# A change to a kernel

A Trainium2 kernel in raw Bass. Each change is traced through the code before it is run; then its result is given, and at the end why.

## The inputs

From the reference program:

~~~python
kernel_name = 'mk_xattn_ffn_d1_seqx_r8_5d8995'
~~~

The reference program's inputs, by name, type and shape:

~~~text
x: float32 [64, 64, 128]
ctx_1024: float32 [64, 64, 128]
mask_1xSxS2_bf1: bool [1, 64, 64]
L0_xattn_w_q: float32 [128, 128]
L0_xattn_w_k: float32 [128, 128]
L0_xattn_w_v: float32 [128, 128]
L0_xattn_w_p: float32 [128, 128]
L0_xattn_w_o: float32 [128, 128]
L0_xattn_b_u: float32 [16, 8]
L0_xattn_b_v: float32 [16, 8]
L0_ffn_Wg: float32 [128, 8]
L0_ffn_bg: float32 [8]
L0_ffn_W1: float32 [8, 128, 128]
L0_ffn_b1: float32 [8, 128]
L0_ffn_W2: float32 [8, 128, 128]
L0_ffn_b2: float32 [8, 128]
~~~

## The kernel

This version passes the check below. Parts that the changes do not touch are left out, as marked.

~~~python
from contextlib import ExitStack
import concourse.bass as bass
from concourse import mybir
F32 = mybir.dt.float32
BF16 = mybir.dt.bfloat16
U8 = mybir.dt.uint8
ALU = mybir.AluOpType
ACT = mybir.ActivationFunctionType
AX = mybir.AxisListType.X
B, T, D = 64, 64, 128
H, DK = 16, 8
HP = H // 2
E = 8
GB = 16
G = B // GB
GT = GB * T
HT = GT // 2
TT = HT // 128
NT = GT // 128
IH = 16
NM = H // 4
NQ = G * NM
NU = 2 * NQ
EPS = 1e-5
SCALE = float(DK) ** -0.5
NEG = 1e30
Q_PART = (0, 0, 0, 1, 1, 2)
K_PART = (0, 1, 2, 0, 1, 0)
NS = len(Q_PART)
RUNS_K = ((0, 3, 0, 1), (3, 2, 0, 1), (5, 1, 0, 1))
RUNS_Q = ((0, 3, 0, 0), (3, 2, 1, 0), (5, 1, 2, 0))
KC = NS * 2 * DK
KB = KC + 6
VW = DK + 1
def schedule():
    GAP = (0, None)
    def front(k):
        items = []
        for hf in range(2):
            items += [(0, ("load", k, hf)), (0, ("ln1", k, hf)), (9, ("cT", k, hf)), GAP, (9, ("xT", k, hf)),
                      (9, ("k", k, hf)), GAP, (9, ("q", k, hf)), (14, ("v", k, hf)), GAP]
        return items + [(0, ("stack", k))]
# ... lines 43 to 63 left out
    def fill(out, items, share):
        cost = 0
        while items and cost < share:
            c, item = items.pop(0)
            if item is None:
                break
            out.append(item)
            cost += c
    def worth(items):
        return sum(c for c, _ in items)
# ... lines 74 to 81 left out
    for g in range(G + 1):
# ... lines 83 to 88 left out
        for s in range(slots):
# ... lines 90 to 98 left out
            if half == 1:
                out.append(("rows", u))
        out += [item for _, item in ahead + behind if item]
    return out
MISC = ("xT", "cT", "q", "k", "v", "aT", "proj", "x2T", "gate", "ohT", "sel", "out")
def xattn_moe_kernel(nc, x, ctx_in, mask, w_q, w_k, w_v, w_p, w_o, b_u, b_v, Wg, bg, W1, b1, W2, b2,
# ... lines 105 to 110 left out
    q_dram = nc.dram_tensor("q_parts", (G, 3, D, GT), BF16, kind="Internal").ap()
    k_dram = nc.dram_tensor("k_parts", (G, 3, D, GT), BF16, kind="Internal").ap()
    p_dram = nc.dram_tensor("p_parts", (3, D, 128), BF16, kind="Internal").ap()
    c_dram = nc.dram_tensor("c_parts", (3, H, 128), BF16, kind="Internal").ap()
    ctx = ExitStack()
    with ctx:
        def sb(name, shape, dt=F32):
            return ctx.enter_context(nc.sbuf_tensor(name, shape, dt))
        def sem(name):
            return ctx.enter_context(nc.semaphore(name))
# ... lines 121 to 129 left out
        perm, pe_rev, shift_f = (picked[:, 1, 128 * i:128 * i + 128] for i in range(3))
        rev = picked[:, 2, 0:256].rearrange("p (a t) -> p a t", a=2)
        cst = picked[0:H, 3, 0:256].rearrange("p (a t) -> p a t", a=2)
        w1 = sb("w1", [128, E, 128])
        w2 = sb("w2", [128, E, 128])
        wg = sb("wg", [128, E])
        bg_row = sb("bg_row", [128, E])
        b_uv = sb("b_uv", [128, 2])
        b_perm = sb("b_perm", [128, 2])
        b12 = sb("b12", [E, 2, 128])
        mask_u = sb("mask_u", [128, 64], U8)
        mask_f = sb("mask_f", [128, 64])
        mask_neg = sb("mask_neg", [64, 2, 64], BF16)
        ident_h = sb("ident_h", [128, 128], BF16)
        shift_sel = sb("shift_sel", [128, 128], BF16)
        bias_diff = sb("bias_diff", [128, 1])
        bias_heads = sb("bias_heads", [128, H])
        any_key = sb("any_key", [128, 4])
        rev_part = sb("rev_part", [128, 3, 128], BF16)
        cst_part = sb("cst_part", [H, 3, 128], BF16)
        b12_rest = sb("b12_rest", [E, 2, 128])
        b12_part = sb("b12_part", [E, 2, 3, 128], BF16)
        b12_rows = sb("b12_rows", [3 * E, 2, 128], BF16)
        pos = sb("pos", [128, HP, 128], BF16)
        x_in = sb("x_in", [128, TT, D])
        c_in = sb("c_in", [128, TT, D])
        stats = sb("stats", [128, TT, 6])
        mv = sb("mv", [128, TT, 2])
        vare = sb("vare", [128, TT])
        rstd = sb("rstd", [128, TT])
        mhalf = sb("mhalf", [128, TT])
        xn = sb("xn", [128, TT, D])
        xT = sb("xT", [128, HT])
        cT = sb("cT", [128, HT])
        qf = sb("qf", [128, HT])
        kf = sb("kf", [128, HT])
        r1q = sb("r1q", [128, HT])
        r1k = sb("r1k", [128, HT])
        r1_of = {"q": r1q, "k": r1k}
        q_part = sb("q_part", [128, 3, GT], BF16)
        k_part = sb("k_part", [128, 3, GT], BF16)
        q_st = [sb(f"q_st{i}", [128, HP // 2, 2, GT], BF16) for i in range(3)]
        k_st = [sb(f"k_st{i}", [128, HP // 2, GT], BF16) for i in range(3)]
        val = [sb(f"val{i}", [128, GB, HP, 2 * VW]) for i in range(2)]
        colmax = sb("colmax", [128, 2, 32])
        rowmax = sb("rowmax", [128, 32])
        rowmax_h = sb("rowmax_h", [128, 32], BF16)
        shift_v = sb("shift_v", [128, 2, 32], BF16)
        shift_x = sb("shift_x", [128, 2, 2, 16, 32], BF16)
        prob = sb("prob", [128, 2, 2 * GB, T])
        att = sb("att", [128, NT, HP, 2 * VW])
        rden = sb("rden", [128, TT * H])
        att_n = sb("att_n", [128, 2, TT, D])
        x_res = sb("x_res", [128, TT, D])
        aT = sb("aT", [128, HT])
        x1 = sb("x1", [128, 2, TT, D])
        stats2 = sb("stats2", [128, TT, 6])
        mv2 = sb("mv2", [128, TT, 2])
        vare2 = sb("vare2", [128, TT])
        rstd2 = sb("rstd2", [128, TT])
        xn2 = sb("xn2", [128, TT, D])
        x2T = sb("x2T", [128, HT])
        logit = sb("logit", [128, TT, E])
        top = sb("top", [128, TT])
        first = sb("first", [128, TT])
        is_top = sb("is_top", [128, TT, E])
        key = sb("key", [128, TT, E])
        onehot = sb("onehot", [128, TT, 3, E])
        ohT = sb("ohT", [3 * E, HT], BF16)
        chosen = sb("chosen", [128, E, HT], BF16)
        hid = sb("hid", [128, HT])
        yT = sb("yT", [128, HT])
        ps = ctx.enter_context(nc.psum_tensor("ps", [128, 8, 512], F32))
        score = [[ps[:, 2 * p + ih, :] for ih in range(2)] for p in range(2)]
        row_ps = ps[:, 4, 0:64]
        pv_ps = ps[:, 4, 64:64 + NT * 4 * VW]
        ffn_ps = ps[:, 5, :]
        misc = [ps[:, 6, :], ps[:, 7, :]]
        names = """mhalf first_consts late_consts w_perm b_ps b_perm ones consts zeroed val_zeroed prep bias_heads rev ph_rev ph_cst rev_split cst_split bias_split p_out c_out pos_in bias_in
            x_in c_in stats mv vare rstd xn xT cT cT_used qf qh r1q qm ql kf kh r1k km kl q_out k_out q_in0 q_in1 q_in2 k_in0 k_in1 k_in2 v_in
            scored colmaxed rows rowmaxed rowmax_h shift_v shift_x shifted prob pv att
            rden attn_n aT x_res x1 stats2 mv2 vare2 rstd2 xn2 x2T logit top is_top key first onehot ohT
            chosen picked_v picked_p up down hid yT y_out stored0 stored1 full0 full1 free0 free1 ffn_full ffn_free proj_done
            xT_used q_done k_done gated hid_used yT_used aT_used""".split()
        S = {n: sem("s_" + n) for n in names}
        full = [S["full0"], S["full1"]]
        free = [S["free0"], S["free1"]]
        q_in = [S[f"q_in{i}"] for i in range(3)]
        k_in = [S[f"k_in{i}"] for i in range(3)]
        stored = [S["stored0"], S["stored1"]]
        N_CONST = 11
        def fill_wait(eng, item):
            n = turn[item] if isinstance(item, tuple) else item
            if n >= 2:
                eng.wait_ge(free[n % 2], n // 2)
            return misc[n % 2], full[n % 2]
        def read_wait(eng, item):
            n = turn[item] if isinstance(item, tuple) else item
            eng.wait_ge(full[n % 2], n // 2 + 1)
            return misc[n % 2], free[n % 2]
        def pick(eng, done, what, c, e, n):
            eng.wait_ge(S["chosen"], E * c + e + 1)
            if what == "up":
                eng.wait_ge(S["x2T"], c + 1)
                src = x2T
            else:
                eng.wait_ge(S["hid"], c + 1)
                src = hid
            if n >= 2:
                m = n - 2
                half, kind, i = m // E, (m // (E // 2)) % 2, m % (E // 2)
                eng.wait_ge(S[("up", "down")[kind]], E * half + 2 * i + e % 2 + 1)
            eng.tensor_tensor(picked[:, 2 * (e % 2) + n % 2, :], src[:], chosen[:, e, :], ALU.mult).then_inc(done, 1)
        block = ctx.enter_context(nc.Block())
        @block.sync
        def _(sp):
            for dst, src in ((ident[:], c_ident), (wq_in, w_q), (wk_in, w_k), (wv[:], w_v)):
                sp.dma_start(dst, src).then_inc(S["first_consts"], 16)
            sp.dma_start(x_in[:], x_t[0]).then_inc(S["x_in"], 16)
            sp.dma_start(c_in[:], c_t[0]).then_inc(S["c_in"], 16)
            for dst, src in ((small[:], c_small), (perm, c_perm),
                             (b_uv[:, 0:1], b_u.rearrange("h (d one) -> (h d) one", one=1)),
                             (b_uv[:, 1:2], b_v.rearrange("h (d one) -> (h d) one", one=1)),
                             (pe_rev, c_pe), (wp_in, w_p), (shift_f, c_shift),
                             (mask_u[0:64, :], mask[0]), (mask_u[64:128, :], mask[0]),
                             (b12[:, 0, :], b1), (b12[:, 1, :], b2)):
                sp.dma_start(dst, src).then_inc(S["consts"], 16)
            for i in range(3):
                sp.dma_start(q_st[i][KC:KB, :, :, :], c_ones.bitcast(BF16)).then_inc(S["ones"], 16)
            for item in steps:
                what, k = item[0], item[1]
                if what == "load":
                    c = 2 * k + item[2]
                    if c:
                        sp.wait_ge(S["xn"], c * TT)
                        sp.dma_start(x_in[:], x_t[c]).then_inc(S["x_in"], 16)
                        sp.wait_ge(S["cT"], c)
                        sp.dma_start(c_in[:], c_t[c]).then_inc(S["c_in"], 16)
                    if c == 1:
                        sp.wait_ge(S["rev_split"], 4)
                        sp.dma_start(p_dram.rearrange("s p t -> p s t"), rev_part[:]).then_inc(S["p_out"], 16)
                        sp.wait_ge(S["cst_split"], 4)
                        sp.dma_start(c_dram.rearrange("s h t -> h s t"), cst_part[:]).then_inc(S["c_out"], 16)
                        sp.wait_ge(S["bias_split"], 4)
                        for s in range(3):
                            sp.dma_start(b12_rows[s * E:(s + 1) * E, :, :], b12_part[:, :, s, :])\
                              .then_inc(S["bias_in"], 16)
                        sp.wait_ge(S["p_out"], 16)
                        for h2 in range(2):
                            for s, n_slot, part, step in RUNS_K:
                                r = (h2 * NS + s) * DK
                                for mh in range(2):
                                    src = p_dram[part:part + n_slot, 64 * mh + 32 * h2:64 * mh + 32 * h2 + 32]
                                    sp.dma_start(pos[r:r + n_slot * DK, 4 * mh:4 * mh + 4, :],
                                                 src.rearrange("s (d q) t -> s d q t", q=4))\
                                      .then_inc(S["pos_in"], 16)
                        sp.wait_ge(S["c_out"], 16)
                        sp.dma_start(pos[KC:KB, :, :], c_dram.rearrange("s (h2 q) t -> (s h2) q t", h2=2))\
                          .then_inc(S["pos_in"], 16)
                elif what == "stack":
                    sp.wait_ge(S["qh"], 2 * k + 2)
# ... lines 291 to 299 left out
                    if k == 0:
                        sp.wait_ge(S["zeroed"], 3)
                    for m in range(2):
                        n = 2 * k + m
                        if n >= 3:
                            sp.wait_ge(S["scored"], 2 * NM * (n - 2))
                        for h2 in range(2):
                            rows = slice(64 * m + 32 * h2, 64 * m + 32 * h2 + 32)
                            for s, n_slot, part, _ in RUNS_K:
                                r = (h2 * NS + s) * DK
                                src = k_dram[k, part:part + n_slot, rows]
                                sp.dma_start(k_st[n % 3][r:r + n_slot * DK, :, :],
                                             src.rearrange("s (d q) t -> s d q t", q=4)).then_inc(k_in[n % 3], 16)
                            for s, n_slot, part, _ in RUNS_Q:
                                r = (h2 * NS + s) * DK
                                src = q_dram[k, part:part + 1, rows].broadcast_to([n_slot, 32, GT])
                                sp.dma_start(q_st[n % 3][r:r + n_slot * DK, :, h2, :],
                                             src.rearrange("s (d q) t -> s d q t", q=4)).then_inc(q_in[n % 3], 16)
                    if k == 0:
                        for dst, src in ((wo[:], w_o), (wg[:], Wg), (bg_row[:], bg.partition_broadcast(128)),
                                         (w1[:], W1.rearrange("e d i -> d e i")),
                                         (w2[:], W2.rearrange("e i d -> i e d"))):
                            sp.dma_start(dst, src).then_inc(S["late_consts"], 16)
                elif what == "load_x1":
                    c = 2 * k + item[2]
# ... lines 325 to 334 left out
        def _(pool):
            pool.memset(mhalf[:], -0.5).then_inc(S["mhalf"], 1)
            def inverse_root(c, stat, variance, scaled, root, suffix):
                pool.wait_ge(S["mv" + suffix], TT * (c + 1))
                if c:
                    pool.wait_ge(S["rstd" + suffix], c)
                    pool.wait_ge(S["xn" + suffix], TT * c)
                pool.tensor_scalar(scaled[:], variance, EPS, None, ALU.add).then_inc(S["vare" + suffix], 1)
                pool.wait_ge(S["vare" + suffix], c + 1)
                if c == 0:
                    pool.wait_ge(S["mhalf"], 1)
                pool.tensor_tensor(root[:], scaled[:], mhalf[:], ALU.pow).then_inc(S["rstd" + suffix], 1)
            for item in steps:
                what, k = item[0], item[1]
# ... lines 349 to 378 left out
        def _(act):
            for item in steps:
                what, k = item[0], item[1]
                if what == "shift":
# ... lines 383 to 387 left out
                    for iq in range(2):
                        i = (2 * ih + iq) * IH
                        act.activation(prob[:, v % 2, :, i:i + IH], score[u % 2][iq].rearrange(
                            "p (hb i) -> p hb i", i=IH), ACT.Exp, scale=SCALE).then_inc(S["prob"], 1)
                    continue
                if what == "pv":
# ... lines 394 to 413 left out
                elif what in ("q", "k"):
                    bank, done = read_wait(act, item)
                    full_f, part = (qf, q_part) if what == "q" else (kf, k_part)
                    if c:
                        act.wait_ge(S["r1" + what], c)
                    func, args = (ACT.Identity, {"bias": b_perm[:, 0:1]}) if what == "q" else (ACT.Copy, {})
                    if what == "q" and c == 0:
                        act.wait_ge(S["b_perm"], 1)
                    act.activation(full_f[:], bank, func, **args).then_inc(S[what + "f"], 1)
                    if k and hf == 0:
# ... lines 424 to 427 left out
                elif what == "v" :
# ... lines 429 to 431 left out
                    if c == 0:
                        act.wait_ge(S["val_zeroed"], 6)
                    for bp in range(2):
                        for hpar in range(2):
                            dst = val[k % 2][64 * hpar:64 * hpar + 64, :, :, :].rearrange(
                                "p (n bp) h v -> p n bp h v", bp=2)[:, hf * TT:(hf + 1) * TT, bp, :,
                                                                    hpar * VW:hpar * VW + DK]
                            src = bank[64 * bp:64 * bp + 64, :].rearrange(
                                "p (n hpar h d) -> p n hpar h d", n=TT, hpar=2, d=DK)[:, :, hpar, :, :]
                            act.activation(dst, src, ACT.Copy).then_inc(S["v_in"], 1)
                    act.wait_ge(S["v_in"], 4 * (c + 1))
# ... lines 443 to 454 left out
                        act.wait_ge(S["picked_v"], E * (c - 1) + E // 2)
                        act.wait_ge(S["picked_p"], E * (c - 1) + E // 2)
                    act.activation(x2T[:], bank, ACT.Copy).then_inc(S["x2T"], 1)
                    act.wait_ge(S["x2T"], c + 1)
                    act.sem_inc(done, 1)
                elif what == "ohT":
                    bank, done = read_wait(act, item)
                    if c:
                        act.wait_ge(S["ffn_full"], 2 * c)
                    act.activation(ohT[:], bank[0:3 * E, :], ACT.Copy).then_inc(S["ohT"], 1)
                    act.wait_ge(S["ohT"], c + 1)
                    act.sem_inc(done, 1)
                elif what == "sel":
                    e = item[3]
                    bank, done = read_wait(act, item)
                    if c:
                        act.wait_ge(S["picked_p" if e % 2 else "picked_v"], E * (c - 1) + E // 2 + e // 2 + 1)
                    act.activation(chosen[:, e, :], bank, ACT.Copy).then_inc(S["chosen"], 1)
                    act.wait_ge(S["chosen"], E * c + e + 1)
                    act.sem_inc(done, 1)
                elif what == "gelu":
                    act.wait_ge(S["ffn_full"], 2 * c + 1)
                    if c:
                        act.wait_ge(S["picked_v"], E * c)
                        act.wait_ge(S["picked_p"], E * c)
                    act.activation(hid[:], ffn_ps, ACT.Gelu).then_inc(S["hid"], 1)
                elif what == "y":
                    act.wait_ge(S["ffn_full"], 2 * c + 2)
                    if c:
                        act.wait_ge(S["yT_used"], c)
                    act.activation(yT[:], ffn_ps, ACT.Copy).then_inc(S["yT"], 1)
        @block.vector
        def _(dve):
            dve.wait_ge(S["first_consts"], 16 * 4)
            def permute(dst, src):
                for hpar in range(2):
                    for mh in range(2):
                        o = dst[:, 64 * mh:64 * mh + 64].rearrange("k (r hpar ml) -> k hpar ml r", hpar=2, ml=2)
                        i = src[:, 64 * hpar + 32 * mh:64 * hpar + 32 * mh + 32].rearrange("k (ml r) -> k ml r", ml=2)
                        dve.tensor_copy(o[:, hpar, :, :], i).then_inc(S["w_perm"], 1)
            permute(wq, wq_in)
            permute(wk, wk_in)
            def setup():
                dve.wait_ge(S["consts"], 16 * N_CONST)
                permute(wp, wp_in)
                dve.wait_ge(S["b_ps"], 1)
                dve.tensor_copy(b_perm[:], score[0][0][:, 0:2]).then_inc(S["b_perm"], 1)
                dve.tensor_copy(ident_h[:], ident[:]).then_inc(S["prep"], 1)
                dve.tensor_copy(shift_sel[:], shift_f).then_inc(S["prep"], 1)
                dve.tensor_copy(mask_f[:], mask_u[:]).then_inc(S["prep"], 1)
                dve.wait_ge(S["b_perm"], 1)
                dve.tensor_tensor(bias_diff[:], b_perm[:, 1:2], b_perm[:, 0:1], ALU.subtract).then_inc(S["prep"], 1)
                dve.wait_ge(S["prep"], 4)
                dve.tensor_scalar(bias_heads[:], head_of, bias_diff[:, 0:1], None, ALU.mult)\
                   .then_inc(S["bias_heads"], 1)
                for h2 in range(2):
                    dve.tensor_scalar(mask_neg[:, h2, :], mask_f[0:64, :], 1.0, NEG, ALU.subtract, ALU.mult)\
                       .then_inc(S["prep"], 1)
                dve.tensor_reduce(any_key[:, 0:1], mask_f[:], AX, ALU.max).then_inc(S["prep"], 1)
                dve.wait_ge(S["prep"], 7)
                dve.reciprocal(any_key[:, 1:2], any_key[:, 0:1]).then_inc(S["prep"], 1)
                dve.wait_ge(S["prep"], 8)
                dve.tensor_tensor(any_key[:, 2:3], any_key[:, 0:1], any_key[:, 1:2], ALU.mult).then_inc(S["prep"], 1)
                dve.wait_ge(S["ph_rev"], 1)
                dve.tensor_copy(rev[:, 0, :], score[0][1][:, 0:128]).then_inc(S["rev"], 1)
                dve.wait_ge(S["rev"], 1)
                split(rev[:, 0, :], rev[:, 1, :], [rev_part[:, s, :] for s in range(3)], S["rev_split"], 0)
                dve.wait_ge(S["ph_cst"], 1)
                dve.tensor_copy(cst[:, 0, :], score[1][0][0:H, 0:128]).then_inc(S["rev"], 1)
                dve.wait_ge(S["rev"], 2)
                split(cst[:, 0, :], cst[:, 1, :], [cst_part[:, s, :] for s in range(3)], S["cst_split"], 0)
                split(b12[:], b12_rest[:], [b12_part[:, :, s, :] for s in range(3)], S["bias_split"], 0)
            def zeros():
                for i in range(3):
                    dve.memset(q_st[i][0:KC, :, :, :], 0.0).then_inc(S["zeroed"], 1)
                    if i < 2:
                        dve.memset(val[i][:], 0.0).then_inc(S["val_zeroed"], 1)
                        dve.wait_ge(S["val_zeroed"], 3 * i + 1)
                        for hpar in range(2):
                            dve.memset(val[i][64 * hpar:64 * hpar + 64, :, :, hpar * VW + DK], 1.0)\
                               .then_inc(S["val_zeroed"], 1)
            def split(whole, rest, parts, done, n):
                dve.tensor_copy(parts[0], whole).then_inc(done, 1)
                dve.wait_ge(done, n + 1)
                dve.tensor_tensor(rest, whole, parts[0], ALU.subtract).then_inc(done, 1)
                dve.wait_ge(done, n + 2)
                dve.tensor_copy(parts[1], rest).then_inc(done, 1)
                dve.wait_ge(done, n + 3)
                dve.tensor_tensor(parts[2], rest, parts[1], ALU.subtract).then_inc(done, 1)
            def norm_stats(c, tiles, stat, agg, suffix):
                if c:
                    dve.wait_ge(S["xn" + suffix], TT * c)
                    dve.wait_ge(S["rstd" + suffix], c)
                for t in range(TT):
                    dve.bn_stats(stat[:, t, :], tiles(t)).then_inc(S["stats" + suffix], 1)
                for t in range(TT):
                    dve.wait_ge(S["stats" + suffix], TT * c + t + 1)
                    dve.bn_aggr(agg[:, t, :], stat[:, t, :]).then_inc(S["mv" + suffix], 1)
            def norm_apply(c, tiles, agg, root, dst, suffix):
                dve.wait_ge(S["rstd" + suffix], c + 1)
                dve.wait_ge(S["mv" + suffix], TT * (c + 1))
                for t in range(TT):
                    dve.tensor_scalar(dst[:, t, :], tiles(t), agg[:, t, 0:1], root[:, t:t + 1],
                                      ALU.subtract, ALU.mult).then_inc(S["xn" + suffix], 1)
            for item in steps:
                what, k = item[0], item[1]
                if what == "setup":
                    setup()
                    continue
                if what == "zeros":
                    zeros()
                    continue
                if what == "scores":
                    u = k
                    if u >= 2:
                        dve.wait_ge(S["rows"], u - 1)
                    for ih in (item[2],):
                        dve.wait_ge(S["scored"], 2 * u + ih + 1)
                        dve.tensor_reduce(colmax[:, u % 2, ih * 16:(ih + 1) * 16],
                                          score[u % 2][ih].rearrange("p (b i) -> p b i", i=32), AX, ALU.max,
                                          apply_transpose=True).then_inc(S["colmaxed"], 1)
                    continue
                if what == "rows":
                    u = k
                    dve.wait_ge(S["rows"], u + 1)
                    if u:
                        dve.wait_ge(S["shift_v"], u)
                    dve.tensor_reduce(rowmax[:], row_ps.rearrange("p (jh i) -> p i jh", jh=2), AX, ALU.max)\
                       .then_inc(S["rowmaxed"], 1)
                    dve.wait_ge(S["rowmaxed"], u + 1)
                    dve.tensor_copy(rowmax_h[:], rowmax[:]).then_inc(S["rowmax_h"], 1)
                    dve.wait_ge(S["rowmax_h"], u + 1)
                    if u >= 2:
                        dve.wait_ge(S["shift_x"], 2 * (u - 1))
                    dve.scalar_tensor_tensor(shift_v[:, u % 2, :], rowmax_h[:], minus_lo, rowmax[:],
                                             ALU.mult, ALU.add).then_inc(S["shift_v"], 1)
                    continue
                if len(item) < 3 or what in ("load", "load_x1"):
                    continue
                hf = item[2]
                c = 2 * k + hf
                cols = slice(hf * HT, (hf + 1) * HT)
                if what == "ln1":
                    dve.wait_ge(S["x_in"], 16 * (c + 1))
                    norm_stats(c, lambda t: x_in[:, t, :], stats, mv, "")
                    if c:
                        dve.wait_ge(S["xT_used"], c)
                    norm_apply(c, lambda t: x_in[:, t, :], mv, rstd, xn, "")
                elif what in ("q", "k"):
                    full_f, part, rest = (qf, q_part, r1q) if what == "q" else (kf, k_part, r1k)
                    dve.wait_ge(S[what + "f"], c + 1)
# ... lines 606 to 613 left out
                elif what == "norm":
                    dve.wait_ge(S["att"], NM * (k + 1))
                    sums = att[:, hf * TT:(hf + 1) * TT, :, :].rearrange("p n h (hpar v) -> p (n h hpar) v", hpar=2)
                    if c:
                        dve.wait_ge(S["attn_n"], 2 * c)
                    dve.reciprocal(rden[:], sums[:, :, DK]).then_inc(S["rden"], 1)
                    dve.wait_ge(S["rden"], c + 1)
                    if c >= 2:
                        dve.wait_ge(S["aT_used"], c - 1)
                    for hpar in range(2):
                        dve.scalar_tensor_tensor(
                            att_n[:, hf, :, :].rearrange("p n (hpar h d) -> p n hpar h d", hpar=2, d=DK)[:, :, hpar, :, :],
                            att[:, hf * TT:(hf + 1) * TT, :, hpar * VW:hpar * VW + DK], any_key[:, 2:3],
                            rden[:].rearrange("p (n h hpar) -> p n h hpar", n=TT, hpar=2)[:, :, :, hpar]
                            .unsqueeze(3).broadcast_to([128, TT, HP, DK]), ALU.mult, ALU.mult)\
                           .then_inc(S["attn_n"], 1)
# ... lines 630 to 643 left out
                elif what == "gate":
# ... lines 645 to 647 left out
                    else:
                        dve.wait_ge(S["late_consts"], 16 * 5)
                    dve.tensor_tensor(logit[:], bank[:, 0:TT * E].rearrange("p (n e) -> p n e", e=E),
                                      bg_row[:].unsqueeze(1).broadcast_to([128, TT, E]), ALU.add)\
                       .then_inc(S["logit"], 1)
                    dve.wait_ge(S["logit"], c + 1)
                    dve.sem_inc(done, 1)
                    dve.tensor_reduce(top[:], logit[:], AX, ALU.max).then_inc(S["top"], 1)
                    dve.wait_ge(S["top"], c + 1)
                    dve.tensor_tensor(is_top[:], logit[:], top[:].unsqueeze(2).broadcast_to([128, TT, E]),
                                      ALU.is_equal).then_inc(S["is_top"], 1)
                    dve.wait_ge(S["is_top"], c + 1)
                    dve.tensor_tensor(key[:], is_top[:], order.unsqueeze(1).broadcast_to([128, TT, E]),
                                      ALU.mult).then_inc(S["key"], 1)
                    dve.wait_ge(S["key"], c + 1)
                    dve.tensor_reduce(first[:], key[:], AX, ALU.max).then_inc(S["first"], 1)
                    dve.wait_ge(S["first"], c + 1)
                    if c:
                        dve.wait_ge(S["ohT"], c)
                    for s in range(3):
                        last = dve.tensor_tensor(onehot[:, :, s, :], key[:],
                                                 first[:].unsqueeze(2).broadcast_to([128, TT, E]), ALU.is_equal)
                    last.then_inc(S["onehot"], 1)
                elif what == "pick" and item[4] % 2 == 0:
                    kind, e = item[3:]
                    pick(dve, S["picked_v"], kind, c, e, (E // 2) * (2 * c + (kind == "down")) + e // 2)
                elif what == "out":
                    bank, done = read_wait(dve, item)
                    dve.tensor_tensor(x1[:, hf, :, :], bank.rearrange("p (n d) -> p n d", d=D), x1[:, hf, :, :], ALU.add)\
                       .then_inc(S["y_out"], 1)
                    dve.wait_ge(S["y_out"], c + 1)
                    dve.sem_inc(done, 1)
        @block.tensor
        def _(pe):
            def setup():
                pe.wait_ge(S["consts"], 16 * N_CONST)
                pe.matmul(score[0][0][:, 0:2], perm, b_uv[:], start=True, stop=True).then_inc(S["b_ps"], 1)
                pe.wait_ge(S["w_perm"], 12)
                pe.matmul(score[0][1][:, 0:128], wp, pe_rev, start=True, stop=True).then_inc(S["ph_rev"], 1)
                pe.wait_ge(S["bias_heads"], 1)
                pe.wait_ge(S["rev"], 1)
                pe.matmul(score[1][0][0:H, 0:128], bias_heads[:], rev[:, 0, :], start=True, stop=True)\
                  .then_inc(S["ph_cst"], 1)
            def transposes(item, tiles, rows=128):
                bank, done = fill_wait(pe, item)
                for t in range(TT):
                    last = pe.transpose(bank[0:rows, t * 128:(t + 1) * 128], tiles(t), ident[:])
                return last, done
            def pv(v):
                g, m = divmod(v, NM)
                pe.wait_ge(S["prob"], 4 * (v + 1))
                pe.wait_ge(S["v_in"], 8 * (g + 1))
                pe.wait_ge(S["rowmaxed"], min(2 * v + 3, NU))
                if v:
                    pe.wait_ge(S["att"], v)
                for b in range(GB):
                    r = 64 * (b % 2)
                    for h2 in range(2):
                        at = ((b // 2) * 2 + h2) * 2 * VW
                        last = pe.matmul(pv_ps[r:r + 64, at:at + 2 * VW], prob[:, v % 2, h2 * GB + b, :],
                                         val[g % 2][:, b, 2 * m + h2, :], start=True, stop=True)
                last.then_inc(S["pv"], 1)
            for item in steps:
                what, k = item[0], item[1]
                if what == "setup":
                    setup()
                elif what == "scores":
                    u = k
                    v, ih = divmod(u, 2)
                    n, ml = divmod(v, NM // 2)
                    m = v % NM
                    if ih == 0 and ml == 0 and item[2] == 0:
                        pe.wait_ge(q_in[n % 3], 16 * 6 * (n // 3 + 1))
                        pe.wait_ge(k_in[n % 3], 16 * 6 * (n // 3 + 1))
                    if u == 0 and item[2] == 0:
                        pe.wait_ge(S["prep"], 7)
                        pe.wait_ge(S["rev"], 2)
                        pe.wait_ge(S["pos_in"], 16 * 13)
                        pe.wait_ge(S["ones"], 16 * 3)
                    if u >= 2:
                        pe.wait_ge(S["prob"], 2 * (u - 2) + item[2] + 1)
                    qs, ks = q_st[n % 3], k_st[n % 3]
                    for iq in (item[2],):
                        bank = score[u % 2][iq]
                        i0 = (2 * ih + iq) * IH
                        rows = [bank[64 * hpar:64 * hpar + 64, :].rearrange("p (h2 b i) -> p h2 b i", h2=2, b=GB)
                                for hpar in range(2)]
                        query = [qs[:, 2 * hpar + ml, :, :].rearrange("p h2 (b t) -> p h2 b t", b=GB)
                                 for hpar in range(2)]
                        for hpar in range(2):
                            for b in range(GB):
                                pe.matmul(rows[hpar][:, :, b, :], ks[0:KC, 2 * hpar + ml, b * T:(b + 1) * T],
                                          query[hpar][0:KC, :, b, i0:i0 + IH], start=(b == 0), stop=False,
                                          skip_group_check=True)
                        for hpar in range(2):
                            for i in range(IH):
                                t = T - 1 - i0 - i
                                pe.matmul(rows[hpar][:, :, :, i], pos[0:KB, 4 * (m // 2) + 2 * hpar + ml, t:t + T],
                                          query[hpar][0:KB, :, :, i0 + i], start=False, stop=False,
                                          skip_group_check=True)
                        pe.matmul(bank, mask_neg[:].rearrange("p a j -> p (a j)"),
                                  ident_h[0:64, i0:i0 + IH].unsqueeze(1).broadcast_to([64, 2 * GB, IH]),
                                  start=False, stop=True, skip_group_check=True).then_inc(S["scored"], 1)
                elif what == "rows":
                    u = k
                    pe.wait_ge(S["colmaxed"], 2 * (u + 1))
                    if u >= 3:
                        pe.wait_ge(S["att"], (u - 1) // 2)
                    for h2 in range(2):
                        r = slice(64 * h2, 64 * h2 + 64)
                        for part in range(2):
                            o = slice(64 * h2 + 32 * part, 64 * h2 + 32 * part + 32)
                            last = pe.matmul(row_ps[o, :], colmax[r, u % 2, :], ident[r, r], start=True, stop=True)
                    last.then_inc(S["rows"], 1)
                elif what == "pv":
                    pv(k)
                elif what == "shift":
                    u = k
                    pe.wait_ge(S["shift_x"], 2 * (u + 1))
                    for ih in range(2):
                        last = pe.matmul(score[u % 2][ih], shift_sel[:], shift_x[:, u % 2, ih, :, :], start=False,
                                         stop=True, skip_group_check=True)
                    last.then_inc(S["shifted"], 1)
                elif what in ("load", "load_x1", "stack", "ln1", "ln2", "norm", "zeros", "pick"):
                    pass
                else:
                    hf = item[2]
                    c = 2 * k + hf
                    if what == "xT":
                        pe.wait_ge(S["xn"], TT * (c + 1))
                        if c == 0:
                            pe.wait_ge(S["first_consts"], 16 * 4)
                        last, done = transposes(item, lambda t: xn[:, t, :])
                        last.then_inc(done, 1)
                        pe.wait_ge(done, turn[item] // 2 + 1)
                        pe.sem_inc(S["xT_used"], 1)
                    elif what == "cT":
                        pe.wait_ge(S["c_in"], 16 * (c + 1))
                        last, done = transposes(item, lambda t: c_in[:, t, :])
                        last.then_inc(done, 1)
                    elif what == "q":
                        bank, done = fill_wait(pe, item)
                        pe.wait_ge(S["xT"], c + 1)
                        if c == 0:
                            pe.wait_ge(S["w_perm"], 8)
                        pe.matmul(bank, wq[:], xT[:], start=True, stop=True).then_inc(done, 1)
                        pe.wait_ge(done, turn[item] // 2 + 1)
                        pe.sem_inc(S["q_done"], 1)
                    elif what == "k":
                        bank, done = fill_wait(pe, item)
                        pe.wait_ge(S["cT"], c + 1)
                        pe.matmul(bank, wk[:], cT[:], start=True, stop=True).then_inc(done, 1)
                    elif what == "v":
                        bank, done = fill_wait(pe, item)
                        for t in range(TT):
                            last = pe.matmul(bank[:, t * 128:(t + 1) * 128], cT[:, t * 128:(t + 1) * 128], wv[:],
                                             start=True, stop=True)
                        last.then_inc(done, 1)
                        pe.wait_ge(done, turn[item] // 2 + 1)
                        pe.sem_inc(S["cT_used"], 1)
                    elif what == "aT":
                        pe.wait_ge(S["attn_n"], 2 * (c + 1))
                        last, done = transposes(item, lambda t: att_n[:, hf, t, :])
                        last.then_inc(done, 1)
                        pe.wait_ge(done, turn[item] // 2 + 1)
                        pe.sem_inc(S["aT_used"], 1)
                    elif what == "proj":
                        bank, done = fill_wait(pe, item)
                        pe.wait_ge(S["aT"], c + 1)
                        if c == 0:
                            pe.wait_ge(S["late_consts"], 16 * 5)
                        for t in range(TT):
                            last = pe.matmul(bank[:, t * 128:(t + 1) * 128], aT[:, t * 128:(t + 1) * 128], wo[:],
# ... lines 821 to 846 left out
                    elif what in ("up", "down"):
# ... lines 848 to 855 left out
                        pe.matmul(ffn_ps, (w1 if what == "up" else w2)[:, e, :], picked[:, 2 * (e % 2) + n % 2, :],
                                  start=(e == 0), stop=False).then_inc(S[what], 1)
                    elif what in ("gelu", "y"):
                        if c == 0 and what == "gelu":
                            pe.wait_ge(S["bias_in"], 48)
                        pe.matmul(ffn_ps, b12_rows[:, 0 if what == "gelu" else 1, :], ohT[:], start=False, stop=True)\
                          .then_inc(S["ffn_full"], 1)
                    elif what == "out":
# ... lines 864 to 868 left out
def constants():
# ... lines 870 to 877 left out
    p = np.arange(128)
    mh, h2, d, hpar, ml = p // 64, p // 32 % 2, p // 4 % 8, p // 2 % 2, p % 2
    perm = np.zeros((128, 128), np.float32)
    perm[((hpar * 2 + mh) * 2 + ml) * 16 + h2 * 8 + d, p] = 1.0
    small[p, h2 * 8 + mh * 4 + hpar * 2 + ml] = 1.0
    part, own = p // 32 % 2, p % 32
    small[:, 16] = -1.0 * (part == 1)
    small[p, 17 + own] = 1.0
    small[:, 49:57] = E - np.arange(E)
    shift = np.where((p // 64)[:, None] == (p // 64)[None, :], -1.0, 0.0).astype(np.float32)
    ones = np.zeros((6, HP // 2, 2, GT), np.uint16)
    for row in range(6):
        ones[row, :, row % 2, :] = 0x3F80
    return {"c_ident": ident, "c_pe": pe, "c_small": small, "c_shift": shift, "c_perm": perm, "c_ones": ones}
_INS = ["x", "ctx_1024", "mask_1xSxS2_bf1", "L0_xattn_w_q", "L0_xattn_w_k", "L0_xattn_w_v", "L0_xattn_w_p",
        "L0_xattn_w_o", "L0_xattn_b_u", "L0_xattn_b_v", "L0_ffn_Wg", "L0_ffn_bg", "L0_ffn_W1", "L0_ffn_b1",
        "L0_ffn_W2", "L0_ffn_b2"]
def kernel(**inputs):
# ... lines 896 to 898 left out
    from concourse.bass_utils import run_bass_kernel_spmd as _run
    nc = _bacc.Bacc("TRN2", target_bir_lowering=False, num_devices=1)
    arrays, args = {}, []
    def give(name, a):
        arrays[name] = a
        args.append(nc.dram_tensor(name, a.shape, _mybir.dt.from_np(a.dtype), kind="ExternalInput").ap())
# ... lines 905 to 909 left out
    args.append(nc.dram_tensor("out_0_dram", (B, T, D), _mybir.dt.float32, kind="ExternalOutput").ap())
# ... lines 911 to 914 left out
~~~

## The check

Each version is built for the chip and then run in the instruction-level simulator with its race detector on. The run must end, and the outputs must be finite and agree with the reference within bounds. A version can fail by a data race, a semaphore race, a deadlock, NaN or inf, wrong values, a read of memory that it has not written, or a refusal by the build. The simulator fills memory that was never written with NaN and refuses most reads of bytes that still belong to an earlier tile.

## Change 1, to the kernel above

~~~diff
--- before.py
+++ after.py
@@ -205,7 +205,7 @@
         pv_ps = ps[:, 4, 64:64 + NT * 4 * VW]
         ffn_ps = ps[:, 5, :]
         misc = [ps[:, 6, :], ps[:, 7, :]]
-        names = """mhalf first_consts late_consts w_perm b_ps b_perm ones consts zeroed val_zeroed prep bias_heads rev ph_rev ph_cst rev_split cst_split bias_split p_out c_out pos_in bias_in
+        names = """mhalf first_consts late_consts w_perm b_ps b_perm ones consts zeroed k_zeroed val_zeroed prep bias_heads rev ph_rev ph_cst rev_split cst_split bias_split p_out c_out pos_in bias_in
             x_in c_in stats mv vare rstd xn xT cT cT_used qf qh r1q qm ql kf kh r1k km kl q_out k_out q_in0 q_in1 q_in2 k_in0 k_in1 k_in2 v_in
             scored colmaxed rows rowmaxed rowmax_h shift_v shift_x shifted prob pv att
             rden attn_n aT x_res x1 stats2 mv2 vare2 rstd2 xn2 x2T logit top is_top key first onehot ohT
@@ -527,6 +527,7 @@
             def zeros():
                 for i in range(3):
                     dve.memset(q_st[i][0:KC, :, :, :], 0.0).then_inc(S["zeroed"], 1)
+                    dve.memset(k_st[i][KC:KB, :, :], 0.0).then_inc(S["k_zeroed"], 1)
                     if i < 2:
                         dve.memset(val[i][:], 0.0).then_inc(S["val_zeroed"], 1)
                         dve.wait_ge(S["val_zeroed"], 3 * i + 1)
@@ -724,6 +725,7 @@
                         pe.wait_ge(S["rev"], 2)
                         pe.wait_ge(S["pos_in"], 16 * 13)
                         pe.wait_ge(S["ones"], 16 * 3)
+                        pe.wait_ge(S["k_zeroed"], 3)
                     if u >= 2:
                         pe.wait_ge(S["prob"], 2 * (u - 2) + item[2] + 1)
                     qs, ks = q_st[n % 3], k_st[n % 3]
@@ -736,8 +738,8 @@
                                  for hpar in range(2)]
                         for hpar in range(2):
                             for b in range(GB):
-                                pe.matmul(rows[hpar][:, :, b, :], ks[0:KC, 2 * hpar + ml, b * T:(b + 1) * T],
-                                          query[hpar][0:KC, :, b, i0:i0 + IH], start=(b == 0), stop=False,
+                                pe.matmul(rows[hpar][:, :, b, :], ks[0:KB, 2 * hpar + ml, b * T:(b + 1) * T],
+                                          query[hpar][0:KB, :, b, i0:i0 + IH], start=(b == 0), stop=False,
                                           skip_group_check=True)
                         for hpar in range(2):
                             for i in range(IH):
~~~

### Trace

**Step 1. The hunks.**
- Names: adds the semaphore `k_zeroed`.
- `zeros()`: adds a DVE memset of `k_st[i][KC:KB, :, :]` for i = 0, 1, 2, each adding 1 to `k_zeroed`.
- PE `scores`, u == 0 and item[2] == 0: adds `pe.wait_ge(S["k_zeroed"], 3)`.
- Content matmuls: both operands widen from rows `0:KC` to `0:KB`, for `k_st` and `q_st`. Output banks and flags stay.

**Step 2. Sizes.** DK = 8 and NS = 6, so KC = 6·2·8 = 96 and KB = 102. HP = 8 and GT = 1024, so `k_st[i]` is [128, 4, 1024] BF16. The memset covers partitions 96..101, the full 4×1024 elements each. All lies inside the declared tensor, so SBUF use does not grow.

**Step 3. Semaphore supply.** By line of the list the names number 22, 29, 11, 18, 17 and 7, which makes 104; the new one makes 105. The Trainium skill's overview gives 256 per NeuronCore. There is room.

**Step 4. Is the memset legal?** VectorE writes SBUF, BF16, start partition 96, a quadrant start. It has no tensor input, so the hazard of two SBUF inputs in different quadrants does not arise. Its neighbours are the memsets of `q_st[i]` and `val[i]`, all on other bytes. The following `dve.wait_ge(S["val_zeroed"], 3 * i + 1)` counts another semaphore: 1 for i = 0, 4 for i = 1, as before.

**Step 5. Does anything else hold or overwrite `k_st` rows 96..101?** The loads write `r:r + n_slot * DK`, r = (h2·6 + s)·8. For h2 = 0: 0..23, 24..39, 40..47. For h2 = 1: 48..71, 72..87, 88..95. The last row is 95. Six DMAs match the wait of 16·6·(n//3+1). With G = 4 and NM = 4, n runs 0..7, so buffers 0 and 1 are loaded three times, buffer 2 twice; the zeros survive every load. Left-out lines 121 to 129 may set up views, but `k_st` is created after them, so they cannot name it.

**Step 6. Could the memset race with the first load?** SP starts after `zeroed` reaches 3, which fires on the third q memset, possibly before the third k memset ends. DMA for k_st touches partitions 0..95 and the memset 96..101. The byte sets are disjoint, so no order is needed.

**Step 7. Who writes the new query rows?** `q_st[i][KC:KB, :, :, :]` comes from `c_ones`, shape (6, 4, 2, 1024), with `ones` raised 16 for each i. PE waits for 48 before u = 0. The q loads also end at row 95, and the q memset covers `0:KC`. Rows 96..101 therefore hold 1.0 or 0.0 in every slot, for all t.

**Step 8. Does PE see the zeros on every trip?** At u = 0, item[2] = 0, PE waits for `k_zeroed` ≥ 3, exactly the total of the three increments, all made by DVE memsets on completion. One wait therefore covers buffers 0, 1 and 2. A middle trip, u = 16, has v = 8, n = 4, buffer 1; the last, u = 31, has v = 15, n = 7, buffer 1. Both follow that wait on PE's queue. No clear or second producer exists.

**Step 9. Can the new wait deadlock?** PE already waits for `q_in[0]`, whose loads stand behind SP's `zeroed` ≥ 3. After the third q memset, DVE issues the third k memset with no wait between. The new wait adds no dependency on PE's later work, and schedule lines left out cannot separate those two adjacent instructions.

**Step 10. Operand shapes and banks.** The stationary slice is [102, 64]; the moving slice is [102, 2, 16], 32 columns. Output `rows[hpar][:, :, b, :]` is [64, 2, 16]. Contraction extents match and remain below 128. The positional matmuls already contract 102 rows with the same query rows. Start partitions stay 0, and output partitions stay 0 or 64. `start=(b == 0)` still clears the two written quadrants once per hpar, before b = 1..15 and the positional terms.

**Step 11. Are values altered?** The added six products per output are 0.0 times 1.0 or 0.0, hence zero, with finite factors. The constant terms in `pos[KC:KB]` enter only through the positional matmul, once, as before. No double bias follows.

**Step 12. Later reuse.** SP reloads buffer n % 3 for n ≥ 3 after `scored` ≥ 8(n−2). For n = 3 that is 8, the last mask matmul of n = 0's scores, issued after all reads of the widened rows. TensorE matmuls complete in program order, per the Trainium skill's tensor engine page. The widened rows are not rewritten anyway.

**Step 13. Weighing.** No fault was found. The riskiest new access is PE's read of `k_st` rows 96..101, closed by `pe.wait_ge(S["k_zeroed"], 3)`. The forecast is a pass with unchanged scores.

Verdict before the run: it passes the check (chance of passing: 97 in 100).

### Result

The version passed the check.

## Why change 1 passed

A near version read memory that it had not written, or went out of bounds:

~~~text
RuntimeError: Attempt to read data for sbuf tensor k_st0 (id: 53) accessed memory that's partially uninitialized
~~~

From that version to this one:

~~~diff
--- before.py
+++ after.py
@@ -206,5 +206,5 @@
         ffn_ps = ps[:, 5, :]
         misc = [ps[:, 6, :], ps[:, 7, :]]
-        names = """mhalf first_consts late_consts w_perm b_ps b_perm ones consts zeroed val_zeroed prep bias_heads rev ph_rev ph_cst rev_split cst_split bias_split p_out c_out pos_in bias_in
+        names = """mhalf first_consts late_consts w_perm b_ps b_perm ones consts zeroed k_zeroed val_zeroed prep bias_heads rev ph_rev ph_cst rev_split cst_split bias_split p_out c_out pos_in bias_in
             x_in c_in stats mv vare rstd xn xT cT cT_used qf qh r1q qm ql kf kh r1k km kl q_out k_out q_in0 q_in1 q_in2 k_in0 k_in1 k_in2 v_in
             scored colmaxed rows rowmaxed rowmax_h shift_v shift_x shifted prob pv att
@@ -528,4 +528,5 @@
                 for i in range(3):
                     dve.memset(q_st[i][0:KC, :, :, :], 0.0).then_inc(S["zeroed"], 1)
+                    dve.memset(k_st[i][KC:KB, :, :], 0.0).then_inc(S["k_zeroed"], 1)
                     if i < 2:
                         dve.memset(val[i][:], 0.0).then_inc(S["val_zeroed"], 1)
@@ -725,4 +726,5 @@
                         pe.wait_ge(S["pos_in"], 16 * 13)
                         pe.wait_ge(S["ones"], 16 * 3)
+                        pe.wait_ge(S["k_zeroed"], 3)
                     if u >= 2:
                         pe.wait_ge(S["prob"], 2 * (u - 2) + item[2] + 1)
~~~

The change widens the content matmuls to `ks[0:KB, ...]`, so PE also reads `k_st` rows 96..101 (KC = 6·2·8 = 96, KB = 102). The printed loads into `k_st` end at row 95: their last run starts at (6+5)·8 = 88 and has 8 rows. Only the added `dve.memset(k_st[i][KC:KB, :, :], 0.0)` fills the rest.

The near version has neither that memset nor the semaphore and the wait. Its message names `k_st0` as "partially uninitialized". That fits the first content matmul at n = 0, where rows 0..95 are loaded and 96..101 are not; the message does not print the instruction, so this reading is likely.

The deciding rule comes from the check and the message: every byte of a matmul's operands must have been written before the matmul reads it. `pe.wait_ge(S["k_zeroed"], 3)` orders the three memsets before PE's first read, and PE's later reads follow it. No run of a version with the memset but no wait is shown.

The query side of these rows holds only 1.0 or 0.0 from `c_ones`, loaded before the wait on `ones` passes at 48. The extra products are therefore zero, and the constant terms still enter only through `pos[0:KB]`. Before the change the content matmuls stopped at `ks[0:KC, ...]`, which kept the unwritten rows out.

On a chip. No chip run of this version is shown, and a pass in the simulator leaves that open.

The trace in hindsight. The forecast was right. Steps 5, 7 and 8 decided it: loads end at row 95, the ones fill the query rows, and `k_zeroed` reaches 3 before PE reads. Step 11 closes the values, since 0.0 times 1.0 or 0.0 adds nothing. Recounting gives 104 semaphores before and 105 after, six loads per buffer fill, n from 0 to 7, and 8 for `scored` at n = 3, all as written. The pass settles, for the simulator, the supply of semaphores and the absence of a deadlock from the added wait. Step 5 touched the left-out lines 121 to 129 but rested on `k_st` being created after them.

To carry over. When a matmul's contraction range is widened over padding rows, find who writes the new rows of both operands in every rotating buffer, which wait orders those writes before the first read, and whether later reloads leave the rows alone. Then check that the extra products are zero.
